# A change to a kernel

A Trainium2 kernel in raw Bass. Each change is traced through the code before it is run; then its result is given, and at the end why.

## The inputs

The reference program's inputs, by name, type and shape:

~~~text
L0_attn_x: float32 [8, 512, 128]
L0_attn_w_qkv: float32 [384, 128]
L0_attn_w_out: float32 [128, 128]
L0_ffn_ln1_g: float32 [128]
L0_ffn_ln1_b: float32 [128]
L0_ffn_ln2_g: float32 [128]
L0_ffn_ln2_b: float32 [128]
L0_ffn_w_qkv: float32 [128, 384]
L0_ffn_w_o: float32 [128, 128]
L0_ffn_w_gate: float32 [128, 8]
L0_ffn_w1: float32 [8, 128, 512]
L0_ffn_b1: float32 [8, 512]
L0_ffn_w2: float32 [8, 512, 128]
L0_ffn_b2: float32 [8, 128]
~~~

## The kernel

This version passes the check below. Parts that the changes do not touch are left out, as marked.

~~~python
from contextlib import ExitStack
import numpy as np
import concourse.bass as bass
from concourse import mybir
F32 = mybir.dt.float32
BF16 = mybir.dt.bfloat16
U32 = mybir.dt.uint32
ALU = mybir.AluOpType
ACT = mybir.ActivationFunctionType
AX_X = mybir.AxisListType.X
P = 128
B, T, C = 8, 512, 128
NT = T // P
H, HD = 16, 8
# ... lines 15 to 19 left out
NEG = -3e38
LOCAL, CAUSAL = 0, 1
# ... lines 22 to 35 stand in the diff
}
STEPS = {layer: GROUPS * len(CHUNKS[layer]) for layer in CHUNKS}
# ... lines 38 to 57 stand in the diff
class Iteration:
    def __init__(self, pair, rep):
# ... lines 60 to 62 left out
    def exists(self, off):
        return 0 <= self.rep + off < UNITS
    def layer(self, off):
        return LOCAL if self.rep + off < B else CAUSAL
    def unit(self, off):
        return self.pair * 2 + (self.parity + off)
    def batch(self, off):
        return self.unit(off) - (0 if self.layer(off) == LOCAL else B)
    def slot(self, off):
        return (self.parity + off) % 2
    def same_parity_before(self, off):
        return self.pair + (self.parity + off) // 2
# ... lines 75 to 78 left out
    def jobs(self, step):
        return JOBS[self.layer_now].get(step, ())
    def banks_at(self, step):
        if not self.exists(1) or step not in MAX_STEPS[self.layer_now]:
            return range(0)
# ... lines 84 to 89 stand in the diff
        def sb(name, shape, dt=F32):
            return ctx.enter_context(nc.sbuf_tensor(name, shape, dt))
        def sem(name):
            return ctx.enter_context(nc.semaphore(name))
        tokens = sb("tokens", [P, B, NT, C])
        resid = sb("resid", [P, B, NT, C])
# ... lines 96 to 103 left out
        norms = sb("norms", [P, 4])
        ident = sb("ident", [P, P])
# ... lines 106 to 111 stand in the diff
        parts = [sb(f"parts_{s}", [P, PARTS, T], BF16) for s in "qk"]
        rest = [sb(f"rest_{s}", [P, T]) for s in "qk"]
        q_st = [sb(f"q_st{i}", [P, H, T], BF16) for i in range(2)]
        k_st = [sb(f"k_st{i}", [P, H, T], BF16) for i in range(2)]
        v_aug = [sb(f"v_aug{i}", [P, NT, H, VW]) for i in range(2)]
        row_max = [sb(f"row_max{i}", [P, NT, H]) for i in range(2)]
# ... lines 118 to 124 stand in the diff
        y = sb("y", [P, NT, C])
        moe_in = sb("moe_in", [P, NT, C])
        moe_in_t = sb("moe_in_t", [P, T])
        norm_sb = {kind: (sb(f"stats_{kind}", [P, NT, 6]), sb(f"mean_var_{kind}", [P, NT, 2]), sb(f"var_eps_{kind}", [P, NT]),
                          sb(f"rstd_{kind}", [P, NT])) for kind in ("x1", "h", "moe", "final")}
# ... lines 130 to 134 left out
        gap = sb("gap", [P, NT])
        gap_exp = sb("gap_exp", [P, NT])
# ... lines 137 to 149 left out
        max_ps = [bank(f"max_ps{i}") for i in range(2)]
        o_ps = [bank(f"o_ps{i}") for i in range(2)]
# ... lines 152 to 158 stand in the diff
        consts = sem("consts")
# ... lines 160 to 166 stand in the diff
        h_ready = sem("h_ready")
        xt_ps, xt_sb = sem("xt_ps"), sem("xt_sb")
        q_ps, k_ps = sem("q_ps"), sem("k_ps")
        part0 = [sem(f"part0_{s}") for s in "qk"]
        rest_ready = [sem(f"rest_{s}_ready") for s in "qk"]
# ... lines 172 to 178 stand in the diff
        hi_ready, lo_ready = sem("hi_ready"), sem("lo_ready")
        shift_in = [sem(f"shift_in{i}") for i in range(2)]
        scores_ready = sem("scores_ready")
        exp_done = sem("exp_done")
        masked = sem("masked")
        pv_done = sem("pv_done")
        o_copied = sem("o_copied")
        ot_ps, inv_ready, on_ready = sem("ot_ps"), sem("inv_ready"), sem("on_ready")
        ont_ps, ont_sb = sem("ont_ps"), sem("ont_sb")
        proj_ps, y_ready = sem("proj_ps"), sem("y_ready")
        LN = {}
        for kind in ("x1", "h", "moe", "final"):
            LN[kind] = [sem(f"ln_{kind}_{what}") for what in ("stats", "mean", "var", "rstd")]
        x1_ready = sem("x1_ready")
        sum_ready = sem("sum_ready")
        moe_in_ready = sem("moe_in_ready")
        xf_ps, xf_sb, xf_kept = sem("xf_ps"), sem("xf_sb"), sem("xf_kept")
        logits_ps, logits_sb = sem("logits_ps"), sem("logits_sb")
        routed = sem("routed")
        gap_exped = sem("gap_exped")
# ... lines 199 to 203 left out
        ROUTE = ("vals", "idx", "idf", "sum", "w0", "w1", "eq0", "eq1", "p0", "p1", "gates")
# ... lines 205 to 209 left out
        def chunks_before(it, off):
            return it.before(off, GROUP * STEPS[LOCAL], GROUP * STEPS[CAUSAL])
        def steps_before(it, off):
            return it.before(off, STEPS[LOCAL], STEPS[CAUSAL])
        def banks_before(it, off):
            return it.before(off, len(BANKS[LOCAL]), len(BANKS[CAUSAL]))
        dve_stands, pool_stands, sp_stands = sem("dve_stands"), sem("pool_stands"), sem("sp_stands")
# ... lines 217 to 230 left out
        def _(sp):
            def load_tokens(it, off):
# ... lines 233 to 271 stand in the diff
                sp.dma_start(out[b].rearrange("(t p) c -> p t c", p=P), result[:, :, :]).then_inc(result_out, 16)
            run_experts(sp, batch_row)
            sp.wait_ge(result_out, 16 * B)
# ... lines 275 to 280 stand in the diff
            nc.gpsimd.memset(mask_b[:, :, :], 0.0).then_inc(consts, 1)
            pool.wait_ge(consts, 2)
            for one in (ident, ident_b):
# ... lines 284 to 291 left out
            for stack in k_st:
                nc.gpsimd.memset(stack[:, :, :].rearrange("p h t -> p (h t)").bitcast(F32), 0.0).then_inc(pool_zeroed, 1)
            def root(kind, n):
                pool.wait_ge(LN[kind][2], n + 1)
                _, _, var_eps, rstd = norm_sb[kind]
                nc.gpsimd.tensor_tensor(rstd[:, :], var_eps[:, :], neg_half[:, :], ALU.pow).then_inc(LN[kind][3], 1)
# ... lines 298 to 303 stand in the diff
                        ahead = [col + P for _, _, n, col in chunk if it.layer_now == LOCAL and n > P]
                        for c in range(GROUP):
                            n = k * GROUP + c
                            pool.wait_ge(exp_done, chunks_before(it, 0) + n + 1)
                            pool.sem_inc(pool_stands, 1)
                            for columns, sign in ((own, 1), (ahead, -1)):
                                if not columns:
                                    continue
                                step = columns[-1] - columns[0] or P
# ... lines 313 to 317 left out
                                else:
                                    pattern = [[sign, P]]
# ... lines 320 to 336 stand in the diff
            def batch_row(b):
                root("final", b)
            run_experts(pool, batch_row)
        @block.scalar
        def _(act):
# ... lines 342 to 347 left out
            for i, v in enumerate((g1, b1, g2, b2)):
                act.dma_start(norms[:, i:i + 1], v.unsqueeze(1)).then_inc(attn_w, 16)
# ... lines 350 to 354 left out
            nc.scalar.activation(bias1_t[:, :], misc[1][:, C:C + E * FT], ACT.Copy).then_inc(setup_sb, 1)
            act.dma_start(w1_sb[:, :, :], w1.rearrange("e d f -> d e f")).then_inc(moe_w, 16)
            act.dma_start(w2_sb[:, :, :, :].rearrange("p e f c -> p (e f) c"),
                          w2.rearrange("e (f p) c -> p (e f) c", p=P)).then_inc(moe_w, 16)
            act.dma_start(bias2_sb[:, :], bias2).then_inc(moe_w, 16)
# ... lines 360 to 370 stand in the diff
                            n = k * GROUP + c
                            act.wait_ge(scores_ready, chunks_before(it, 0) + n + 1)
# ... lines 373 to 412 stand in the diff
                act.wait_ge(gate_t_ps, b + 1)
                act.wait_ge(bias2_ps, b)
                nc.scalar.activation(gate_t, misc[0][0:E, :], ACT.Copy).then_inc(gate_t_sb, 1)
                for e in range(E):
                    for f in range(FT):
# ... lines 418 to 423 left out
                        nc.scalar.activation(hidden[:, n % RING, :], hidden_ps[f][:, :], ACT.Gelu_apprx_tanh,
                                             bias=bias1_t[:, n:n + 1]).then_inc(hidden_ready, 1)
            run_experts(act, batch_row)
        @block.vector
        def _(dve):
# ... lines 429 to 435 left out
            def norm_stats(kind, n, source, ready):
                stats_done, mean_done, var_done, _ = LN[kind]
                stats, mean_var, var_eps, _ = norm_sb[kind]
                dve.wait_ge(ready, n)
                for t in range(NT):
                    last = nc.vector.bn_stats(stats[:, t, :], source[:, t, :])
                last.then_inc(stats_done, 1)
                dve.wait_ge(stats_done, n + 1)
                dve.sem_inc(dve_stands, 1)
                for t in range(NT):
                    last = nc.vector.bn_aggr(mean_var[:, t, :], stats[:, t, :])
                last.then_inc(mean_done, 1)
                dve.wait_ge(mean_done, n + 1)
                nc.vector.tensor_scalar(var_eps[:, :], mean_var[:, :, 1], EPS, None, ALU.add).then_inc(var_done, 1)
            def norm_apply(kind, n, source, target, ready):
                _, mean_var, _, rstd = norm_sb[kind]
                dve.wait_ge(LN[kind][3], n + 1)
                for t in range(NT):
                    last = nc.vector.tensor_scalar(target[:, t, :], source[:, t, :], mean_var[:, t, 0:1], rstd[:, t:t + 1],
                                                   ALU.subtract, ALU.mult)
# ... lines 456 to 462 stand in the diff
                dve.wait_ge(inv_ready, n + 1)
                dve.wait_ge(ont_ps, floor0(it.unit(-1)))
                nc.vector.tensor_tensor(o_norm[:, t, :].rearrange("p (h d) -> p h d", d=HD), o_view[:, :, 0:HD],
                                        inv_sum[:, :].unsqueeze(2).to_broadcast([P, H, HD]), ALU.mult).then_inc(on_ready, 1)
            def finish(it):
                dve.wait_ge(proj_ps, it.unit(0))
                b = it.batch(-1)
                proj = misc[1][:, :].rearrange("p (t c) -> p t c", c=C)
                if it.layer(-1) == LOCAL:
                    dve.wait_ge(tokens_in, 16)
                    dve.wait_ge(x1_ready, b)
                    nc.vector.tensor_tensor(y[:, :, :], proj, tokens[:, b, :, :], ALU.add).then_inc(y_ready, 1)
                    dve.wait_ge(y_ready, it.unit(0))
                    norm_stats("x1", b, y, x1_ready)
                else:
                    dve.wait_ge(x1_ready, B)
                    dve.wait_ge(moe_in_ready, b)
                    dve.wait_ge(sum_ready, b)
                    nc.vector.tensor_tensor(y[:, :, :], proj, resid[:, b, :, :], ALU.add).then_inc(y_ready, 1)
                    dve.wait_ge(y_ready, it.unit(0))
                    dve.wait_ge(h_ready, b + 1)
                    nc.vector.tensor_tensor(resid[:, b, :, :], y[:, :, :], resid[:, b, :, :], ALU.add).then_inc(sum_ready, 1)
                    norm_stats("moe", b, y, moe_in_ready)
# ... lines 486 to 492 left out
            def route(it):
                b = it.batch(-1)
                done = {name: b * len(ROUTE) + (i + 1) for i, name in enumerate(ROUTE)}
                dve.wait_ge(routed, b * len(ROUTE))
                dve.wait_ge(logits_ps, b + 1)
                nc.vector.tensor_copy(logits[:, :, :].rearrange("p t e -> p (t e)"), misc[1][:, 0:NT * E]).then_inc(logits_sb, 1)
                dve.wait_ge(logits_sb, b + 1)
                dve.sem_inc(dve_stands, 1)
                for t in range(NT):
                    last = nc.vector.max(top_val[:, t, :], logits[:, t, :])
                last.then_inc(routed, 1)
                dve.wait_ge(routed, done["vals"])
                dve.sem_inc(dve_stands, 1)
                for t in range(NT):
                    nc.vector.max_index(top_idx[:, t, :], top_val[:, t, :], logits[:, t, :])
# ... lines 508 to 513 stand in the diff
                nc.vector.reciprocal(top_w[:, 0, :], gap_sum[:, :]).then_inc(routed, 1)
                dve.wait_ge(routed, done["w0"])
                nc.vector.tensor_tensor(top_w[:, 1, :], gap_exp[:, :], top_w[:, 0, :], ALU.mult).then_inc(routed, 1)
                dve.wait_ge(routed, done["w1"])
                for r in range(TOP):
                    nc.vector.tensor_tensor(pick[:, r, :, :], expert_ids[:, :, :],
                                            top_idf[:, :, r:r + 1].to_broadcast([P, NT, E]), ALU.is_equal).then_inc(routed, 1)
                dve.wait_ge(routed, done["eq1"])
                for r in range(TOP):
                    nc.vector.tensor_tensor(pick[:, r, :, :], pick[:, r, :, :],
                                            top_w[:, r, :].unsqueeze(2).to_broadcast([P, NT, E]), ALU.mult).then_inc(routed, 1)
                dve.wait_ge(routed, done["p1"])
# ... lines 526 to 531 stand in the diff
                        dve.wait_ge(max_filled, banks_before(it, 1) + (n + 1))
                        dve.wait_ge(maxt_ps, floor0(it.unit(0)))
# ... lines 534 to 578 stand in the diff
                dve.wait_ge(gate_t_ps, b)
                nc.vector.tensor_copy(gate_now[:, :, :], gates[:, b, :, :]).then_inc(gate_now_ready, 1)
# ... lines 581 to 602 left out
        def _(pe):
            pe.wait_ge(consts, 3)
            pe.wait_ge(attn_w, ATTN_LOADS)
            for s in range(3):
                last = nc.tensor.transpose(misc[0][:, s * C:(s + 1) * C], y[:, s, :], ident[:, :])
# ... lines 608 to 613 stand in the diff
                types = len(CHUNKS[it.layer_now])
                h = (k // types) * GROUP + c
                p = it.slot(0)
                if n == 0:
                    pe.wait_ge(shift_in[p], (it.same_parity_before(0) + 1) * 32)
                pe.wait_ge(exp_done, floor0(chunks_before(it, 0) + (n - 1)))
# ... lines 620 to 622 left out
                last.then_inc(scores_ready, 1)
            def times_v(it, off, k):
                layer = it.layer(off)
                types = len(CHUNKS[layer])
                g, p = k // types, it.slot(off)
                pe.wait_ge(masked, chunks_before(it, off) + (k + 1) * GROUP)
                if k == 0:
                    pe.wait_ge(v_ready, it.unit(off + 1))
                if k % types == 0:
                    pe.wait_ge(o_copied, floor0(it.unit(off) * GROUPS + (g - 1)))
# ... lines 633 to 639 stand in the diff
            def max_bank(it, n):
# ... lines 641 to 649 stand in the diff
                                     k_st[p][:, h0 + m, first:first + keys], start=True, stop=False)
                    tiles = 2 if layer == LOCAL and i > 0 else 1
                    last = nc.tensor.matmul(max_ps[n % 2][:, (m + 1) * keys - tiles * P:(m + 1) * keys], ident_b[:, :],
                                            mask_b[:, 2 - tiles:2, :].rearrange("p n k -> p (n k)"), start=False, stop=True)
                last.then_inc(max_filled, 1)
            def side_jobs(it, k):
# ... lines 656 to 663 stand in the diff
                                                wq_sb[it.layer(1)][:, 2 * C:3 * C], start=True, stop=True)
                    last.then_inc(v_ps, 1)
                if it.exists(-1):
                    for t in range(NT):
# ... lines 668 to 683 stand in the diff
                    for t in range(NT):
                        last = nc.tensor.transpose(misc[0][:, t * P:(t + 1) * P], o_norm[:, t, :], ident[:, :])
                    last.then_inc(ont_ps, 1)
                if "out" in jobs and it.exists(-1):
                    pe.wait_ge(ont_sb, it.unit(0))
# ... lines 689 to 691 left out
                    last.then_inc(proj_ps, 1)
                if "xt" in jobs and it.exists(2):
                    p = it.slot(2)
                    if it.layer(2) == LOCAL:
# ... lines 696 to 713 stand in the diff
                    nc.tensor.matmul(misc[0][:, :], w[:, C:2 * C], x_t[:, :], start=True, stop=True).then_inc(k_ps, 1)
# ... lines 715 to 722 stand in the diff
                    if "route" in jobs:
                        pe.wait_ge(xf_sb, it.batch(0))
                        for t in range(NT):
                            last = nc.tensor.matmul(misc[1][:, t * E:(t + 1) * E], moe_in_t[:, t * P:(t + 1) * P], wg_sb[:, :],
                                                    start=True, stop=True)
# ... lines 728 to 737 stand in the diff
            def iteration(it):
# ... lines 739 to 820 left out
~~~

## The check

Each version is built for the chip and then run in the instruction-level simulator with its race detector on. The run must end, and the outputs must be finite and agree with the reference within bounds. A version can fail by a data race, a semaphore race, a deadlock, NaN or inf, wrong values, a read of memory that it has not written, or a refusal by the build. The simulator fills memory that was never written with NaN and refuses most reads of bytes that still belong to an earlier tile. The race detector takes semaphore waits and drains, with what follows from them, as order. Queue order serves between TensorE's matmuls and transposes, except in the row-tile case below; on another engine it does not order a compute instruction's write after an earlier compute instruction's read, whatever the distance. It also counts as data races, when nothing orders them, two engines on one PSUM bank and 32-partition quadrant, reads included; two matmuls from different row tiles of one tiling mode into one bank and quadrant; and two Pool instructions in which different Q7 cores both read or both write the same 16 partitions, the cores being counted from each operand's start partition. A wait on an engine's compute instruction covers its earlier compute instructions. Most reads of SBUF or PSUM bytes last written under another tensor's name are refused, padding included.

## Change 1, to the kernel above

~~~diff
--- before.py
+++ after.py
@@ -22,14 +22,15 @@
 UNITS = 2 * B
 GROUP = 4
 GROUPS = H // GROUP
-VW = 32
+VW = 16
+QUAD = 32
 Q_PARTS = (0, 0, 0, 1, 1, 2)
 K_PARTS = (0, 1, 2, 0, 1, 0)
 SLOTS = len(Q_PARTS)
 SHIFT_ROW = SLOTS * HD
 SHIFT_ROWS = 2
 PARTS = 3
-QK_DMAS = 2 * SLOTS + 1
+STACK_ROWS = SHIFT_ROW + SHIFT_ROWS
 CHUNKS = {
     LOCAL: (((0, 0, 256, 0), (1, 128, 256, 256)), ((2, 256, 256, 0), (3, 384, 128, 256))),
     CAUSAL: (((0, 0, 512, 0),), ((1, 128, 384, 0), (3, 384, 128, 384)), ((2, 256, 256, 0),)),
@@ -38,20 +39,20 @@
 RING = 2 * GROUP
 def max_banks(layer):
     out = []
-    for i in range(NT):
-        first = max(0, i - 1) * P if layer == LOCAL else 0
-        keys = (i + 1) * P - first
-        heads = T // keys
-        out += [(i, h, heads, first, keys) for h in range(0, H, heads)]
+    for g in range(GROUPS):
+        for i in range(NT):
+            first = max(0, i - 1) * P if layer == LOCAL else 0
+            keys = (i + 1) * P - first
+            heads = T // keys
+            out += [(i, h, heads, first, keys) for h in range(g * GROUP, (g + 1) * GROUP, heads)]
     return out
 BANKS = {layer: max_banks(layer) for layer in (LOCAL, CAUSAL)}
 JOBS = {
-    LOCAL: {1: ("v", "t0"), 2: ("t1", "t2", "t3", "h_stats"), 3: ("on", "h"), 4: ("out", "xt"), 5: ("qk", "norm"), 6: ("xf",),
-            7: ("shift", "route")},
-    CAUSAL: {1: ("v", "t0"), 2: ("t1", "t2", "t3", "h_stats"), 3: ("on", "h"), 4: ("out", "xt"), 5: ("qk", "norm"), 7: ("xf",),
-             8: ("route",), 10: ("shift",)},
+    LOCAL: {0: ("v",), 1: ("xt",), 2: ("qk",), 3: ("t0", "t1"), 4: ("t2", "t3"), 5: ("on",), 6: ("out", "shift")},
+    CAUSAL: {0: ("v",), 1: ("xt",), 2: ("qk",), 3: ("t0", "t1"), 4: ("t2", "t3"), 5: ("on",), 6: ("out",), 8: ("xf",),
+             9: ("route", "shift")},
 }
-MAX_STEPS = {LOCAL: range(2, 7), CAUSAL: range(2, 10)}
+MAX_STEPS = {LOCAL: range(0, 6), CAUSAL: range(0, 9)}
 SEGMENTS = [(-2, 0), (-1, 0), (0, 0), (1, 0), (2, 2), (6, 0), (7, 0), (8, 0), (9, 0), (10, 2), (14, 0), (15, 0), (16, 0)]
 def floor0(n):
     return max(0, n) if isinstance(n, int) else n
@@ -84,6 +85,8 @@
         n, steps = len(BANKS[self.layer(1)]), MAX_STEPS[self.layer_now]
         k = step - steps[0]
         return range(n * k // len(steps), n * (k + 1) // len(steps))
+    def after(self, step):
+        return self.jobs(step - 1)
 def build(nc, x, w_qkv1, w_out1, g1, b1, g2, b2, w_qkv2, w_o2, w_gate, w1, bias1, w2, bias2, out):
     ctx = ExitStack()
     with ctx:
@@ -106,6 +109,7 @@
         ident_b = sb("ident_b", [P, P], BF16)
         mask_b = sb("mask_b", [P, 2, P], BF16)
         ones_b = sb("ones_b", [SHIFT_ROWS, T], BF16)
+        zeros_b = sb("zeros_b", [SHIFT_ROWS, T], BF16)
         expert_ids = sb("expert_ids", [P, NT, E])
         h_in = [sb(f"h_in{i}", [P, NT, C]) for i in range(2)]
         x_t = sb("x_t", [P, T])
@@ -118,7 +122,7 @@
         shift_hi = sb("shift_hi", [H, T], BF16)
         shift_lo = sb("shift_lo", [H, T], BF16)
         probs = sb("probs", [P, RING, T])
-        o_t = sb("o_t", [P, GROUPS, T])
+        o_t = [sb(f"o_t{i}", [P, GROUPS, T]) for i in range(2)]
         inv_sum = sb("inv_sum", [P, H])
         o_norm = sb("o_norm", [P, NT, C])
         o_norm_t = sb("o_norm_t", [P, T])
@@ -152,7 +156,7 @@
         misc = [bank(f"misc{i}") for i in range(2)]
         hidden_ps = score_ps + max_ps
         y_ps = o_ps
-        scratch = nc.dram_tensor("parts_dram", (2, 2, PARTS, P, T), BF16, kind="Internal").ap()
+        scratch = nc.dram_tensor("parts_dram", (2, 2, STACK_ROWS, H, T), BF16, kind="Internal").ap()
         attn_w = sem("attn_w")
         moe_w = sem("moe_w")
         tokens_in = sem("tokens_in")
@@ -160,7 +164,8 @@
         zeroed = sem("zeroed")
         va_cleared = sem("va_cleared")
         pool_zeroed = sem("pool_zeroed")
-        ones_in = sem("ones_in")
+        shift_rows = sem("shift_rows")
+        o_cleared = sem("o_cleared")
         setup_ps = sem("setup_ps")
         setup_sb = sem("setup_sb")
         h_loaded = [sem(f"h_loaded{i}") for i in range(2)]
@@ -172,7 +177,7 @@
         part1 = [sem(f"part1_{s}") for s in "qk"]
         part2 = [sem(f"part2_{s}") for s in "qk"]
         stored = [sem(f"stored_{s}") for s in "qk"]
-        qk_loaded = [sem(f"qk_loaded{i}") for i in range(2)]
+        qk_loaded = [[sem(f"qk_loaded{i}_{g}") for g in range(GROUPS)] for i in range(2)]
         v_ps, v_ready = sem("v_ps"), sem("v_ready")
         max_filled, max_taken = sem("max_filled"), sem("max_taken")
         maxt_ps = sem("maxt_ps")
@@ -233,39 +238,54 @@
                 p = it.slot(off)
                 sp.wait_ge(xt_ps, floor0(it.unit(off - 1)))
                 sp.dma_start(h_in[p][:, :, :], x[it.batch(off)].rearrange("(t p) c -> p t c", p=P)).then_inc(h_loaded[p], 16)
+            def store_parts(it, off):
+                p = it.slot(off)
+                for side, which in ((0, Q_PARTS), (1, K_PARTS)):
+                    sp.wait_ge(part2[side], it.unit(off + 1))
+                    for g in range(GROUPS):
+                        sp.wait_ge(qk_loaded[p][g], floor0(it.same_parity_before(off) * 32))
+                    sp.sem_inc(sp_stands, 1)
+                    for s, part in enumerate(which):
+                        sp.dma_start(scratch[p, side, s * HD:(s + 1) * HD].rearrange("d h t -> h d t"),
+                                     parts[side][:, part, :]).then_inc(stored[side], 16)
+            def load_group(it, off, g):
+                p = it.slot(off)
+                for side in range(2):
+                    sp.wait_ge(stored[side], it.unit(off + 1) * (16 * SLOTS))
+                sp.sem_inc(sp_stands, 1)
+                if it.exists(off - 2):
+                    types = len(CHUNKS[it.layer(off - 2)])
+                    sp.wait_ge(scores_ready, chunks_before(it, off - 2) + (g + 1) * types * GROUP)
+                    sp.sem_inc(sp_stands, 1)
+                heads = slice(g * GROUP, (g + 1) * GROUP)
+                for side, stack in ((0, q_st[p]), (1, k_st[p])):
+                    sp.dma_start(stack[0:STACK_ROWS, heads, :], scratch[p, side, :, heads, :]).then_inc(qk_loaded[p][g], 16)
+            def write_shift(it, off):
+                p = it.slot(off)
+                sp.wait_ge(lo_ready, it.unit(off + 1))
+                for g in range(GROUPS):
+                    sp.wait_ge(qk_loaded[p][g], (it.same_parity_before(off) + 1) * 32)
+                sp.dma_start(q_st[p][SHIFT_ROW:SHIFT_ROW + 1, :, :], shift_hi[:, :]).then_inc(shift_in[p], 16)
+                sp.dma_start(q_st[p][SHIFT_ROW + 1:SHIFT_ROW + 2, :, :], shift_lo[:, :]).then_inc(shift_in[p], 16)
             def iteration(it):
                 if it.exists(2) and it.layer(2) == LOCAL:
                     load_tokens(it, 2)
+                if it.exists(2):
+                    store_parts(it, 2)
+                    for g in range(GROUPS - 1):
+                        load_group(it, 2, g)
                 if it.exists(1):
-                    p = it.slot(1)
-                    sp.wait_ge(stored[0], it.unit(2) * 16)
-                    sp.wait_ge(stored[1], it.unit(2) * 16)
-                    sp.sem_inc(sp_stands, 1)
-                    sp.wait_ge(scores_ready, floor0(chunks_before(it, 0)))
-                    for side, stack, which in ((0, q_st[p], Q_PARTS), (1, k_st[p], K_PARTS)):
-                        for s, part in enumerate(which):
-                            sp.dma_start(stack[s * HD:(s + 1) * HD, :, :],
-                                         scratch[p, side, part].rearrange("(h d) t -> d h t", d=HD)).then_inc(qk_loaded[p], 16)
-                    sp.dma_start(q_st[p][SHIFT_ROW:SHIFT_ROW + SHIFT_ROWS, :, :],
-                                 q_st[p][SHIFT_ROW + SHIFT_ROWS:SHIFT_ROW + 2 * SHIFT_ROWS, :, :]).then_inc(qk_loaded[p], 16)
+                    write_shift(it, 1)
                 if it.exists(2):
-                    p = it.slot(2)
-                    for side in range(2):
-                        sp.wait_ge(part2[side], it.unit(3))
-                        sp.wait_ge(qk_loaded[p], floor0(it.same_parity_before(2) * (16 * QK_DMAS)))
-                        sp.dma_start(scratch[p, side].rearrange("c r t -> r c t"), parts[side][:, :, :]).then_inc(stored[side], 16)
-                if it.exists(1):
-                    p = it.slot(1)
-                    sp.wait_ge(lo_ready, it.unit(2))
-                    sp.wait_ge(qk_loaded[p], (it.same_parity_before(1) + 1) * (16 * QK_DMAS))
-                    sp.dma_start(q_st[p][SHIFT_ROW:SHIFT_ROW + 1, :, :], shift_hi[:, :]).then_inc(shift_in[p], 16)
-                    sp.dma_start(q_st[p][SHIFT_ROW + 1:SHIFT_ROW + 2, :, :], shift_lo[:, :]).then_inc(shift_in[p], 16)
+                    load_group(it, 2, GROUPS - 1)
             sp.wait_ge(consts, 1)
+            for p in range(2):
+                for side, rows in ((0, zeros_b), (1, ones_b)):
+                    sp.dma_start(scratch[p, side, SHIFT_ROW:STACK_ROWS],
+                                 rows[:, :].unsqueeze(1).to_broadcast([SHIFT_ROWS, H, T])).then_inc(shift_rows, 16)
+            sp.wait_ge(shift_rows, 64)
             sp.wait_ge(zeroed, 2)
             sp.wait_ge(pool_zeroed, 2)
-            for p in range(2):
-                sp.dma_start(k_st[p][SHIFT_ROW:SHIFT_ROW + SHIFT_ROWS, :, :],
-                             ones_b[:, :].unsqueeze(1).to_broadcast([SHIFT_ROWS, H, T])).then_inc(ones_in, 16)
             run(sp, iteration)
             def batch_row(b):
                 sp.wait_ge(result_ready, b + 1)
@@ -275,6 +295,7 @@
         @block.gpsimd
         def _(pool):
             nc.gpsimd.memset(neg_half[:, :], -0.5)
+            nc.gpsimd.memset(zeros_b[:, :], 0.0)
             nc.gpsimd.memset(ones_b[:, :], 1.0).then_inc(consts, 1)
             nc.gpsimd.memset(ident[:, :], 0.0)
             nc.gpsimd.memset(ident_b[:, :], 0.0)
@@ -298,6 +319,11 @@
             def iteration(it):
                 types = len(CHUNKS[it.layer_now])
                 for k in range(it.steps):
+                    taken = it.after(k)
+                    if k == 0 and it.exists(2) and it.layer(2) == CAUSAL:
+                        root("h", it.batch(2))
+                    if "out" in taken and it.exists(-1):
+                        root("x1" if it.layer(-1) == LOCAL else "moe", it.batch(-1))
                     if it.exists(0):
                         chunk = CHUNKS[it.layer_now][k % types]
                         own = [col for _, _, _, col in chunk]
@@ -320,17 +346,12 @@
                                 last = nc.gpsimd.affine_select(out=view, in_=view, compare_op=ALU.is_ge, fill=0.0, base=0,
                                                                pattern=pattern, channel_multiplier=-sign)
                             last.then_inc(masked, 1)
-                    jobs = it.jobs(k)
-                    if "qk" in jobs and it.exists(2):
+                    if "qk" in it.after(k - 1) and it.exists(2):
                         for side in range(2):
                             pool.wait_ge(part1[side], it.unit(3))
                             nc.gpsimd.tensor_tensor(parts[side][:, 2, :], rest[side][:, :], parts[side][:, 1, :],
                                                     ALU.subtract).then_inc(part2[side], 1)
-                    if "h_stats" in jobs and it.exists(2) and it.layer(2) == CAUSAL:
-                        root("h", it.batch(2))
-                    if "out" in jobs and it.exists(-1):
-                        root("x1" if it.layer(-1) == LOCAL else "moe", it.batch(-1))
-                    if "xf" in jobs and it.exists(-1) and it.layer(-1) == CAUSAL:
+                    if "xf" in taken and it.exists(-1) and it.layer(-1) == CAUSAL:
                         pool.wait_ge(xf_sb, it.batch(0))
                         nc.gpsimd.tensor_copy(tokens_t[:, it.batch(-1), :], moe_in_t[:, :]).then_inc(xf_kept, 1)
             run(pool, iteration)
@@ -360,11 +381,46 @@
             def copy_o(it, off, g):
                 types = len(CHUNKS[it.layer(off)])
                 act.wait_ge(pv_done, steps_before(it, off) + (g + 1) * types)
-                act.wait_ge(ot_ps, floor0(it.unit(off) * NT))
-                nc.scalar.activation(o_t[:, g, :], o_ps[g % 2][:, :], ACT.Copy).then_inc(o_copied, 1)
+                act.wait_ge(ot_ps, floor0(it.unit(off - 1) * NT))
+                nc.scalar.activation(o_t[it.slot(off)][:, g, :], o_ps[g % 2][:, :], ACT.Copy).then_inc(o_copied, 1)
             def iteration(it):
                 types = len(CHUNKS[it.layer_now])
                 for k in range(it.steps):
+                    taken = it.after(k)
+                    if k == 1 and it.exists(-1):
+                        copy_o(it, -1, GROUPS - 1)
+                    if k > types and k % types == 1 and it.exists(0):
+                        copy_o(it, 0, k // types - 1)
+                    if "on" in taken and it.exists(-1):
+                        act.wait_ge(ont_ps, it.unit(0))
+                        act.wait_ge(proj_ps, floor0(it.unit(-1)))
+                        nc.scalar.activation(o_norm_t[:, :], misc[0][:, :], ACT.Copy).then_inc(ont_sb, 1)
+                    if "xt" in taken and it.exists(2):
+                        act.wait_ge(xt_ps, it.unit(3))
+                        act.wait_ge(v_ps, floor0(it.unit(2)))
+                        if it.layer(2) == LOCAL:
+                            nc.scalar.activation(x_t[:, :], misc[0][:, :], ACT.Copy).then_inc(xt_sb, 1)
+                        else:
+                            nc.scalar.activation(x_t[:, :], misc[0][:, :], ACT.Identity, scale=norms[:, 0:1],
+                                                 bias=norms[:, 1:2]).then_inc(xt_sb, 1)
+                    if "qk" in taken and it.exists(2):
+                        for side, filled, ps in ((0, q_ps, misc[1]), (1, k_ps, misc[0])):
+                            act.wait_ge(filled, it.unit(3))
+                            act.wait_ge(stored[side], floor0(it.unit(2) * (16 * SLOTS)))
+                            nc.scalar.activation(parts[side][:, 0, :], ps[:, :], ACT.Copy).then_inc(part0[side], 1)
+                    if "qk" in it.after(k - 1) and it.exists(2):
+                        for side in range(2):
+                            act.wait_ge(rest_ready[side], it.unit(3))
+                            nc.scalar.activation(parts[side][:, 1, :], rest[side][:, :], ACT.Copy).then_inc(part1[side], 1)
+                    if it.exists(-1) and it.layer(-1) == CAUSAL:
+                        if "xf" in taken:
+                            act.wait_ge(xf_ps, it.batch(0))
+                            act.wait_ge(xf_kept, floor0(it.batch(-1)))
+                            nc.scalar.activation(moe_in_t[:, :], misc[1][:, :], ACT.Identity, scale=norms[:, 2:3],
+                                                 bias=norms[:, 3:4]).then_inc(xf_sb, 1)
+                        if "route" in it.after(k - 1):
+                            act.wait_ge(routed, it.batch(-1) * len(ROUTE) + 2)
+                            nc.scalar.activation(gap_exp[:, :], gap[:, :], ACT.Exp).then_inc(gap_exped, 1)
                     if it.exists(0):
                         width = sum(n for _, _, n, _ in CHUNKS[it.layer_now][k % types])
                         for c in range(GROUP):
@@ -373,40 +429,6 @@
                             act.wait_ge(pv_done, floor0(steps_before(it, 0) + (k - 1)))
                             nc.scalar.activation(probs[:, n % RING, 0:width], score_ps[n % 2][:, 0:width], ACT.Exp,
                                                  scale=SCALE).then_inc(exp_done, 1)
-                    if k == 0 and it.exists(-1):
-                        copy_o(it, -1, GROUPS - 1)
-                    if k > 0 and k % types == 0 and it.exists(0):
-                        copy_o(it, 0, k // types - 1)
-                    jobs = it.jobs(k)
-                    if "on" in jobs and it.exists(-1):
-                        act.wait_ge(ont_ps, it.unit(0))
-                        act.wait_ge(proj_ps, floor0(it.unit(-1)))
-                        nc.scalar.activation(o_norm_t[:, :], misc[0][:, :], ACT.Copy).then_inc(ont_sb, 1)
-                    if "xt" in jobs and it.exists(2):
-                        act.wait_ge(xt_ps, it.unit(3))
-                        act.wait_ge(v_ps, floor0(it.unit(2)))
-                        if it.layer(2) == LOCAL:
-                            nc.scalar.activation(x_t[:, :], misc[0][:, :], ACT.Copy).then_inc(xt_sb, 1)
-                        else:
-                            nc.scalar.activation(x_t[:, :], misc[0][:, :], ACT.Identity, scale=norms[:, 0:1],
-                                                 bias=norms[:, 1:2]).then_inc(xt_sb, 1)
-                    if "qk" in jobs and it.exists(2):
-                        for side, filled, ps in ((0, q_ps, misc[1]), (1, k_ps, misc[0])):
-                            act.wait_ge(filled, it.unit(3))
-                            act.wait_ge(stored[side], floor0(it.unit(2) * 16))
-                            nc.scalar.activation(parts[side][:, 0, :], ps[:, :], ACT.Copy).then_inc(part0[side], 1)
-                        for side in range(2):
-                            act.wait_ge(rest_ready[side], it.unit(3))
-                            nc.scalar.activation(parts[side][:, 1, :], rest[side][:, :], ACT.Copy).then_inc(part1[side], 1)
-                    if it.exists(-1) and it.layer(-1) == CAUSAL:
-                        if "xf" in jobs:
-                            act.wait_ge(xf_ps, it.batch(0))
-                            act.wait_ge(xf_kept, floor0(it.batch(-1)))
-                            nc.scalar.activation(moe_in_t[:, :], misc[1][:, :], ACT.Identity, scale=norms[:, 2:3],
-                                                 bias=norms[:, 3:4]).then_inc(xf_sb, 1)
-                        if "route" in jobs:
-                            act.wait_ge(routed, it.batch(-1) * len(ROUTE) + 2)
-                            nc.scalar.activation(gap_exp[:, :], gap[:, :], ACT.Exp).then_inc(gap_exped, 1)
             run(act, iteration)
             act.wait_ge(pv_done, STEPS_ALL)
             def batch_row(b):
@@ -456,7 +478,7 @@
                 last.then_inc(ready, 1)
             def divide(it, t):
                 n = it.unit(-1) * NT + t
-                o_view = misc[t % 2][:, :].rearrange("p (h w) -> p h w", w=VW)
+                o_view = misc[t % 2][:, :].rearrange("p (h w) -> p h w", w=QUAD)
                 dve.wait_ge(on_ready, n)
                 dve.wait_ge(ot_ps, n + 1)
                 nc.vector.reciprocal(inv_sum[:, :].unsqueeze(2), o_view[:, :, HD:HD + 1]).then_inc(inv_ready, 1)
@@ -508,6 +530,9 @@
                 nc.vector.tensor_tensor(gap[:, :], top_val[:, :, 1], top_val[:, :, 0], ALU.subtract).then_inc(routed, 1)
                 dve.wait_ge(routed, done["idx"])
                 nc.vector.tensor_copy(top_idf[:, :, :], top_idx[:, :, 0:TOP]).then_inc(routed, 1)
+            def weigh(it):
+                b = it.batch(-1)
+                done = {name: b * len(ROUTE) + (i + 1) for i, name in enumerate(ROUTE)}
                 dve.wait_ge(gap_exped, b + 1)
                 nc.vector.tensor_scalar(gap_sum[:, :], gap_exp[:, :], 1.0, None, ALU.add).then_inc(routed, 1)
                 dve.wait_ge(routed, done["sum"])
@@ -526,6 +551,47 @@
                 nc.vector.tensor_tensor(gates[:, b, :, :], pick[:, 0, :, :], pick[:, 1, :, :], ALU.add).then_inc(routed, 1)
             def iteration(it):
                 for k in range(it.steps):
+                    taken = it.after(k)
+                    if it.exists(2) and it.layer(2) == CAUSAL:
+                        b = it.batch(2)
+                        if k == 0:
+                            dve.wait_ge(x1_ready, b + 1)
+                            norm_stats("h", b, resid[:, b, :, :], h_ready)
+                        if k == 1:
+                            dve.wait_ge(xt_ps, it.unit(1))
+                            norm_apply("h", b, resid[:, b, :, :], h_in[it.slot(2)], h_ready)
+                    if "v" in taken and it.exists(1):
+                        dve.wait_ge(v_ps, it.unit(2))
+                        dve.wait_ge(zeroed, 4)
+                        dve.wait_ge(pv_done, floor0(steps_before(it, 0)))
+                        nc.vector.tensor_copy(v_aug[it.slot(1)][:, :, :, 0:HD].rearrange("p t h d -> p (t h) d"),
+                                              misc[1][:, :].rearrange("p (n d) -> p n d", d=HD)).then_inc(v_ready, 1)
+                    if "qk" in taken and it.exists(2):
+                        for side, ps in ((0, misc[1]), (1, misc[0])):
+                            dve.wait_ge(part0[side], it.unit(3))
+                            dve.wait_ge(part2[side], floor0(it.unit(2)))
+                            nc.vector.tensor_tensor(rest[side][:, :], ps[:, :], parts[side][:, 0, :],
+                                                    ALU.subtract).then_inc(rest_ready[side], 1)
+                    if it.exists(-1):
+                        for t in range(NT):
+                            if f"t{t}" in taken:
+                                divide(it, t)
+                        if "out" in taken:
+                            finish(it)
+                    if "shift" in taken and it.exists(1):
+                        p = it.slot(0)
+                        dve.wait_ge(maxt_ps, it.unit(2))
+                        if it.exists(0):
+                            dve.wait_ge(shift_in[p], (it.same_parity_before(0) + 1) * 32)
+                        nc.vector.tensor_scalar(shift_hi[:, :], misc[0][0:H, :], -1.0, None, ALU.mult).then_inc(hi_ready, 1)
+                        dve.wait_ge(hi_ready, it.unit(2))
+                        nc.vector.scalar_tensor_tensor(out=shift_lo[:, :], in0=misc[0][0:H, :], scalar=-1.0, in1=shift_hi[:, :],
+                                                       op0=ALU.mult, op1=ALU.subtract).then_inc(lo_ready, 1)
+                    if it.exists(-1) and it.layer(-1) == CAUSAL:
+                        if "route" in taken:
+                            route(it)
+                        if "route" in it.after(k - 1):
+                            weigh(it)
                     for n in it.banks_at(k):
                         i, h, heads, _, keys = BANKS[it.layer(1)][n]
                         p = it.slot(1)
@@ -534,45 +600,8 @@
                         nc.vector.tensor_reduce(row_max[p][:, i, h:h + heads],
                                                 max_ps[n % 2][:, :][:, 0:heads * keys].rearrange("p (h k) -> p h k", k=keys),
                                                 AX_X, ALU.max).then_inc(max_taken, 1)
-                    jobs = it.jobs(k)
-                    if "v" in jobs and it.exists(1):
-                        dve.wait_ge(v_ps, it.unit(2))
-                        dve.wait_ge(zeroed, 4)
-                        dve.wait_ge(pv_done, floor0(steps_before(it, 0)))
-                        nc.vector.tensor_copy(v_aug[it.slot(1)][:, :, :, 0:HD].rearrange("p t h d -> p (t h) d"),
-                                              misc[1][:, :].rearrange("p (n d) -> p n d", d=HD)).then_inc(v_ready, 1)
-                    if it.exists(-1):
-                        for t in range(NT):
-                            if f"t{t}" in jobs:
-                                divide(it, t)
-                    if it.exists(2) and it.layer(2) == CAUSAL:
-                        b = it.batch(2)
-                        if "h_stats" in jobs:
-                            dve.wait_ge(x1_ready, b + 1)
-                            norm_stats("h", b, resid[:, b, :, :], h_ready)
-                        if "h" in jobs:
-                            dve.wait_ge(xt_ps, it.unit(1))
-                            norm_apply("h", b, resid[:, b, :, :], h_in[it.slot(2)], h_ready)
-                    if "norm" in jobs and it.exists(-1):
+                    if "out" in taken and it.exists(-1):
                         finish_norm(it)
-                    if "out" in jobs and it.exists(-1):
-                        finish(it)
-                    if "qk" in jobs and it.exists(2):
-                        for side, ps in ((0, misc[1]), (1, misc[0])):
-                            dve.wait_ge(part0[side], it.unit(3))
-                            dve.wait_ge(part2[side], floor0(it.unit(2)))
-                            nc.vector.tensor_tensor(rest[side][:, :], ps[:, :], parts[side][:, 0, :],
-                                                    ALU.subtract).then_inc(rest_ready[side], 1)
-                    if "route" in jobs and it.exists(-1) and it.layer(-1) == CAUSAL:
-                        route(it)
-                    if "shift" in jobs and it.exists(1):
-                        p = it.slot(0)
-                        dve.wait_ge(maxt_ps, it.unit(2))
-                        dve.wait_ge(shift_in[p], floor0((it.same_parity_before(0) + 1) * 32) if it.exists(0) else 0)
-                        nc.vector.tensor_scalar(shift_hi[:, :], misc[0][0:H, :], -1.0, None, ALU.mult).then_inc(hi_ready, 1)
-                        dve.wait_ge(hi_ready, it.unit(2))
-                        nc.vector.scalar_tensor_tensor(out=shift_lo[:, :], in0=misc[0][0:H, :], scalar=-1.0, in1=shift_hi[:, :],
-                                                       op0=ALU.mult, op1=ALU.subtract).then_inc(lo_ready, 1)
             run(dve, iteration)
             def batch_row(b):
                 dve.wait_ge(routed, (b + 1) * len(ROUTE))
@@ -608,6 +637,10 @@
             last.then_inc(setup_ps, 1)
             nc.tensor.transpose(misc[1][:, 0:C], wo1_raw, ident[:, :])
             nc.tensor.transpose(misc[1][:, C:C + E * FT], bias1_raw, ident[0:E * FT, 0:E * FT]).then_inc(setup_ps, 1)
+            pe.wait_ge(zeroed, 2)
+            for o in o_ps:
+                last = nc.tensor.matmul(o[:, :], q_st[0][:, 0, 0:P], q_st[0][:, 0, :], start=True, stop=True)
+            last.then_inc(o_cleared, 1)
             pe.wait_ge(setup_sb, 1)
             def score_chunk(it, k, c):
                 n = k * GROUP + c
@@ -633,7 +666,7 @@
                 for j, q0, width, col in CHUNKS[layer][k % types]:
                     for c in range(GROUP):
                         slot = (k * GROUP + c) % RING
-                        last = nc.tensor.matmul(o_ps[g % 2][c * VW:(c + 1) * VW, q0:q0 + width], v_aug[p][:, j, g * GROUP + c, :],
+                        last = nc.tensor.matmul(o_ps[g % 2][c * QUAD:c * QUAD + VW, q0:q0 + width], v_aug[p][:, j, g * GROUP + c, :],
                                                 probs[:, slot, col:col + width], start=(j == 0), stop=(j == NT - 1),
                                                 skip_group_check=True)
                 last.then_inc(pv_done, 1)
@@ -641,9 +674,8 @@
                 layer = it.layer(1)
                 i, h0, heads, first, keys = BANKS[layer][n]
                 p = it.slot(1)
-                if n == 0:
-                    pe.wait_ge(qk_loaded[p], (it.same_parity_before(1) + 1) * (16 * QK_DMAS))
-                    pe.wait_ge(ones_in, 32)
+                if i == 0 and first == 0 and h0 % GROUP == 0:
+                    pe.wait_ge(qk_loaded[p][h0 // GROUP], (it.same_parity_before(1) + 1) * 32)
                 pe.wait_ge(max_taken, floor0(banks_before(it, 1) + (n - 1)))
                 for m in range(heads):
                     nc.tensor.matmul(max_ps[n % 2][:, m * keys:(m + 1) * keys], q_st[p][:, h0 + m, i * P:(i + 1) * P],
@@ -656,8 +688,10 @@
                 jobs = it.jobs(k)
                 if "v" in jobs and it.exists(1):
                     pe.wait_ge(rest_ready[0], it.unit(2))
-                    if it.exists(-2) and it.layer(-2) == CAUSAL:
-                        pe.wait_ge(logits_sb, it.batch(-1))
+                    if it.exists(-2):
+                        pe.wait_ge(y_ready, it.unit(-1))
+                        if it.layer(-2) == CAUSAL:
+                            pe.wait_ge(logits_sb, it.batch(-1))
                     pe.wait_ge(xt_sb, it.unit(2))
                     for t in range(NT):
                         last = nc.tensor.matmul(misc[1][:, t * C:(t + 1) * C], x_t[:, t * P:(t + 1) * P],
@@ -668,16 +702,19 @@
                         if f"t{t}" not in jobs:
                             continue
                         if t == 0:
-                            pe.wait_ge(lo_ready, floor0(it.unit(1)) if it.exists(0) else UNITS)
                             pe.wait_ge(o_copied, it.unit(0) * GROUPS)
-                        elif t == 1 and it.exists(1):
+                        if t >= 2:
+                            pe.wait_ge(on_ready, it.unit(-1) * NT + (t - 1))
+                        elif it.exists(2):
+                            pe.wait_ge(rest_ready[1 - t], it.unit(3))
+                        elif t == 0:
+                            pe.wait_ge(lo_ready, it.unit(1) if it.exists(0) else UNITS)
+                        elif it.exists(1):
                             pe.wait_ge(v_ready, it.unit(2))
-                        elif t == 1 and it.exists(-2):
+                        else:
                             pe.wait_ge(logits_sb, it.batch(-1))
-                        else:
-                            pe.wait_ge(on_ready, it.unit(-1) * NT + (t - 1))
                         for g in range(GROUPS):
-                            last = nc.tensor.transpose(misc[t % 2][:, g * P:(g + 1) * P], o_t[:, g, t * P:(t + 1) * P], ident[:, :])
+                            last = nc.tensor.transpose(misc[t % 2][:, g * P:(g + 1) * P], o_t[it.slot(-1)][:, g, t * P:(t + 1) * P], ident[:, :])
                         last.then_inc(ot_ps, 1)
                 if "on" in jobs and it.exists(-1):
                     pe.wait_ge(on_ready, it.unit(0) * NT)
@@ -696,18 +733,16 @@
                         pe.wait_ge(h_loaded[p], (it.same_parity_before(2) + 1) * 16)
                     else:
                         pe.wait_ge(h_ready, it.batch(3))
-                    if it.exists(-1):
-                        pe.wait_ge(ont_sb, it.unit(0))
-                    elif it.exists(0):
+                    if it.exists(0):
                         pe.wait_ge(lo_ready, it.unit(1))
+                    elif it.exists(1):
+                        pe.wait_ge(rest_ready[1], it.unit(2))
                     for t in range(NT):
                         last = nc.tensor.transpose(misc[0][:, t * P:(t + 1) * P], h_in[p][:, t, :], ident[:, :])
                     last.then_inc(xt_ps, 1)
                 if "qk" in jobs and it.exists(2):
                     pe.wait_ge(xt_sb, it.unit(3))
-                    if it.exists(-1):
-                        pe.wait_ge(y_ready, it.unit(0))
-                    elif it.exists(1):
+                    if it.exists(1):
                         pe.wait_ge(v_ready, it.unit(2))
                     w = wq_sb[it.layer(2)]
                     nc.tensor.matmul(misc[1][:, :], w[:, 0:C], x_t[:, :], start=True, stop=True).then_inc(q_ps, 1)
@@ -715,8 +750,6 @@
                 if it.exists(-1) and it.layer(-1) == CAUSAL:
                     if "xf" in jobs:
                         pe.wait_ge(moe_in_ready, it.batch(0))
-                        if it.exists(2):
-                            pe.wait_ge(rest_ready[0], it.unit(3))
                         for t in range(NT):
                             last = nc.tensor.transpose(misc[1][:, t * P:(t + 1) * P], moe_in[:, t, :], ident[:, :])
                         last.then_inc(xf_ps, 1)
@@ -728,10 +761,10 @@
                         last.then_inc(logits_ps, 1)
                 if "shift" in jobs and it.exists(1):
                     pe.wait_ge(max_taken, banks_before(it, 2))
-                    if it.exists(2):
+                    if it.exists(-1):
+                        pe.wait_ge(ont_sb, it.unit(0))
+                    elif it.exists(2):
                         pe.wait_ge(rest_ready[1], it.unit(3))
-                    elif it.exists(-1):
-                        pe.wait_ge(ont_sb, it.unit(0))
                     for i in range(NT):
                         last = nc.tensor.transpose(misc[0][0:H, i * P:(i + 1) * P], row_max[it.slot(1)][:, i, :], ident[:, :])
                     last.then_inc(maxt_ps, 1)
~~~

### Trace

1. The hunks, in diff order.
- Constants: `VW` 32→16, `QUAD = 32`, `STACK_ROWS` = 48+2 = 50.
- `max_banks` is grouped by four heads; `JOBS` and `MAX_STEPS` are moved; `after(step)` gives the jobs of step-1.
- Buffers: `zeros_b` is new, `o_t` is doubled, `scratch` becomes (2,2,50,16,512).
- Semaphores: `shift_rows`, `o_cleared`, and `qk_loaded` per slot and group; `ones_in` is gone.
- SP: `store_parts`, `load_group`, `write_shift`, constant rows in DRAM.
- Pool, ScalarE, VectorE: jobs are taken one step later, before the step's main work; `weigh` is split off `route`.
- TensorE: clearing of `o_ps`, 16-row PV output, waits on `misc` and `qk_loaded`.

2. Bank list. LOCAL per group: i=0 has 128 keys, one bank of 4 heads; i=1..3 have 256 keys, two banks each; 7 per group, 28 in all. CAUSAL: 1+2+4+4 = 11, 44 in all. `if i == 0 and first == 0 and h0 % GROUP == 0` fires once per group, on its first bank, and waits `qk_loaded[p][g]` for 32 per unit: the q and k DMAs. No bank of a group precedes that wait.

3. Stack contents. `store_parts` sends partition h*8+d of `parts` to row s*8+d, head h, the same element order as the old `(h d)`. Destination [16,8,512] and source [128,512] differ in shape with equal counts. Would the builder refuse it? The kept store of `shift_hi` [16,512] into [1,16,512] shows unequal shapes accepted, though only by a unit dim; the printed lines show no rule against this one. Rows 48 and 49 come from `zeros_b` and `ones_b`. `consts` ≥ 1 is incremented by the later `ones_b` memset and so covers `zeros_b`; SP then waits `shift_rows` 64, all four DMAs. Rows 50 and up stay at the initial memset.

4. Store counts. Six DMAs × 16 = 96 per side; `stored[side] >= unit*(16*SLOTS)` is the whole sum. The Trainium skill says that only the full count means landed, and every wait here uses full counts. The next unit's stores follow the loads' waits on SP, so no partial sum can fill in.

5. Could a load hit a stack still being read? Unit u+2 shares a slot with u. For g=0 LOCAL it waits `scores_ready` at base+8, the chunks of k=0,1; for g=3, base+32. CAUSAL: 12 to 48. That covers q, k and the shift rows of those heads. The max reads of unit u lie earlier on TensorE. `write_shift(it, 1)` waits all four groups, and `lo_ready`, which follows all max banks through `maxt_ps`. Scratch reuse waits `qk_loaded[p][g]` of the previous same-parity unit. Ordered on every path.

6. Could SP's order deadlock? It runs store(u+2), groups 0..2, shift(u+1), group 3. Groups 0..2 need scores through LOCAL step 5; the shift needs VectorE at step 7; group 3 needs scores of step 7. None of these scores needs the later SP items: scores of u use `shift_in` from the previous iteration, and max banks of u+1 use loads from there. At rep -2 there is no score wait; at rep -1 unit 0's stacks are being maxed. No cycle.

7. PV rows. Output is now partitions 32c..32c+15, and `copy_o` reads all 128. Rows 16..31 of a quadrant: who writes them? The clearing matmuls write 128×512 of both `o_ps` banks from `q_st[0]` after `zeroed` 2, the threshold SP also uses for q stacks. Nothing printed waits `o_cleared`, but `pv_done` comes from later TensorE work and covers it. The Trainium skill says `first_mm` clears bits, not data, so those rows stay finite. Before SP overwrites `q_st[0]`, it waits `stored`, hence `part2` and `q_ps`, all after the clearing. `divide` views 32-wide heads, columns 0..8, consistent with `QUAD`.

8. `o_t`. At k=1, `copy_o(-1,3)`; LOCAL k=3,5,7 gives g=0,1,2; CAUSAL k=4,7,10 the same. Overwriting slot u%2 needs unit u-2 transposed: `ot_ps >= unit(off-1)*NT` = 4(u-1). Exact. TensorE's `o_copied >= unit(0)*4` before t0 covers all four groups.

9. `misc[0]`: xt (step 1) waits `lo_ready` unit(1), or at rep -1 `rest_ready[1]` = 1. k waits `xt_sb`; t0 waits `rest_ready[1]`; t2 waits t0's `on_ready`; on waits all four; shift waits `ont_sb`. For rep 14, 15 and 16, t0 waits `lo_ready` 15, 16, 16. `misc[1]`: v waits `rest_ready[0]`, `y_ready` unit(-1) and, after a causal unit, `logits_sb`; q waits `v_ready`; t1 waits `rest_ready[0]`, then at rep 14 `v_ready` 16, at rep 15 `logits_sb` 6 and at rep 16 7; t3 waits t1's `on_ready`; proj comes after on's wait; xf waits `moe_in_ready`, after y has read proj; logits wait `xf_sb`. Each previous reader is awaited.

10. Does taking jobs early block engines mutually? xt: TensorE step 1 needs VectorE's `norm_apply` at the start of step 1, which needs Pool's `root("h")` at the start of step 0. qk: TensorE step 2 needs `xt_sb`, ScalarE step 2 start; part0 at ScalarE step 3, rest at VectorE step 3, part1 at ScalarE step 4, part2 at Pool step 4 after masking. on/out: ScalarE step 6 start feeds TensorE step 6. Every dependency points to the same step's start or an earlier one. The interleaving inside TensorE's step is left out.

11. Tail jobs. LOCAL's last job is 6, taken at 7 of 0..7. CAUSAL's route is 9, taken at 10; `weigh` and the exp at 11 of 0..11. Exp waits routed b*11+2, after `gap`; `weigh` waits `gap_exped` b+1. Shift after max: LOCAL max ends at step 5, shift 6; CAUSAL 8 and 9. Nothing is dropped.

12. Other reuse. `shift_hi` overwrite waits `shift_in` of the previous unit when it exists; `row_max` waits `maxt_ps` ≥ unit(0), the slot's former shift. `v_aug` waits `pv_done` for all units before unit(0), the slot's former user included. `finish_norm` follows `finish` with Pool's root at the start of step 7. Space: -8 KiB `v_aug`, +8 KiB `o_t`, +1 KiB `zeros_b`; growth is small.

13. Forecast: no fault is established. The riskiest new access is `copy_o` reading the unwritten half of each `o_ps` quadrant; the clearing matmuls, `last = nc.tensor.matmul(o[:, :], ...)`, covered by `pv_done`, close it. What remains is the builder's view of the store shape and the unprinted TensorE step order. A pass is expected.

Verdict before the run: it passes the check (chance of passing: 77 in 100).

### Result

The version passed the check.

## Why change 1 passed

A near version deadlocked:

~~~text
DeadlockException: Deadlock detected!
simulate(): machine quiescent with 41 timeline(s) still parked — deadlock:
  core 0 I-13930: parked on SemWait { wait: SyncWait { sync_type: semaphore, id: 142, ant_name: Some("lo_ready"), wait_mode: sem_ge_imm, wait_value: Some(16), wait_reg: None }, receive_overhead_ns: 29 }
  core 0 I-1395
~~~

From that version to this one:

~~~diff
--- before.py
+++ after.py
@@ -709,5 +709,5 @@
                             pe.wait_ge(rest_ready[1 - t], it.unit(3))
                         elif t == 0:
-                            pe.wait_ge(lo_ready, UNITS)
+                            pe.wait_ge(lo_ready, it.unit(1) if it.exists(0) else UNITS)
                         elif it.exists(1):
                             pe.wait_ge(v_ready, it.unit(2))
~~~

The tight place is the last iterations, where `it.exists(2)` is false and `t0` falls to `pe.wait_ge(lo_ready, it.unit(1) if it.exists(0) else UNITS)`. At rep 14 this waits for 15. The shifts of reps -1 to 13 supply exactly 15, and rep 13's shift is the previous use of `misc[0]`. At rep 15 the value is `it.unit(1)` = 16. At rep 16 `it.exists(0)` is false and `UNITS` gives 16, where `it.unit(1)` would ask for 17.

The near version waited for `UNITS` = 16 already at rep 14. The sixteenth increment comes from `.then_inc(lo_ready, 1)` after `dve.wait_ge(maxt_ps, it.unit(2))`. Its transposes are TensorE's own "shift" job of rep 14. `JOBS[CAUSAL]` puts "t0" at step 3 and "shift" at step 9, so the wait stands before the work that would satisfy it. The message agrees: instruction I-13930 is parked on `lo_ready` with value 16. It does not name the engine: at rep 14 SP's `write_shift(it, 1)` also waits for `lo_ready` 16, so the parked instruction shown may be TensorE's or SP's, and SP's wait needs the same missing increment. The rule comes from the code: a wait cannot ask for an increment whose cause lies later in the same instruction stream.

The trace in hindsight. The forecast was right. Step 9 decided it: it gives "15, 16, 16" for reps 14 to 16, and these recount correctly. It tests them only as protection of `misc[0]`; neither it nor step 10 asks whether rep 14 could reach 16, which is how the near version hung. Step 13 names the `copy_o` read as riskiest instead.

Step 1 is false in "jobs are taken one step later, before the step's main work": Pool's part 2 runs two steps later, after masking, as step 10 itself says.

Step 3 left the unequal store shapes to the builder and step 10 left TensorE's order inside a step to omitted lines. The pass settles both for this build and simulator run; a chip run is not run.

To carry over. When jobs move between steps of a software pipeline, evaluate each wait in the last iterations, where the usual branch is gone, and check that the increments it counts are caused before that point in the waiting engine's own stream.
